# A change to a kernel

A Trainium2 kernel in raw Bass. Each change is traced through the code before it is run; then its result is given, and at the end why.

## The inputs

From the reference program:

~~~python
kernel_name = 'mk_conv_preact_d1_conv_nhwc128_34a615'
_drawn_inputs = setup_inputs
def setup_inputs(seed: int = 0):
    np.random.seed(seed)
    _w = jnp.asarray
    def _rec_inputs():
        import jax
        import jax.numpy as jnp
        _gk = jax.random.key(seed)
        x = -1.904e-05 + 0.9999 * jax.random.normal(jax.random.fold_in(_gk, 1), (8, 200, 288, 128), jnp.float32)
        return x
    x = _rec_inputs()
    def _L0_conv_setup():
        import jax, jax.numpy as jnp
        import numpy as np
        B, N, L, D, K = (8, 200, 288, 128, 128)
        key = jax.random.key(seed)
        ks = jax.random.split(key, 6)
        s = 1.0 / np.sqrt(D)
        return {'X': jax.random.normal(ks[0], (B, N, L, D), dtype=jnp.float32), 'pattern': jax.random.normal(ks[1], (K, D), dtype=jnp.float32), 'Wq': jax.random.normal(ks[2], (D, D), dtype=jnp.float32) * s, 'bq': jax.random.normal(ks[3], (D,), dtype=jnp.float32) * s, 'Wk': jax.random.normal(ks[4], (D, D), dtype=jnp.float32) * s, 'bk': jax.random.normal(ks[5], (D,), dtype=jnp.float32) * s}
    _L0_conv_all = _L0_conv_setup()
    _L0_conv_in = {k: v for k, v in _L0_conv_all.items() if k in ('pattern', 'Wq', 'bq', 'Wk', 'bk', )}
    del _L0_conv_all
    return {
        "x": x,
        "L0_conv_pattern": _L0_conv_in["pattern"],
        "L0_conv_Wq": _L0_conv_in["Wq"],
        "L0_conv_bq": _L0_conv_in["bq"],
        "L0_conv_Wk": _L0_conv_in["Wk"],
        "L0_conv_bk": _L0_conv_in["bk"],
    }
def setup_inputs(seed=0):
    import zlib
    import numpy as np
    out = dict(_drawn_inputs(seed))
    spreads = {}
    factors = {'L0_conv_bq': 4.64, 'L0_conv_bk': 8.0}
    for name, (base, spread) in spreads.items():
        noise = np.random.default_rng([zlib.crc32(name.encode()), seed]).standard_normal(out[name].shape)
        drawn = base * np.exp(spread * noise) if base else spread * noise
        out[name] = jnp.asarray(drawn.astype(out[name].dtype))
    for name, factor in factors.items():
        out[name] = (out[name] * factor).astype(out[name].dtype)
    return out
~~~

## The kernel

This version passes the check below.

~~~python
from contextlib import ExitStack
import concourse.bass as bass
from concourse import mybir
ALU = mybir.AluOpType
ACT = mybir.ActivationFunctionType
F32 = mybir.dt.float32
AX_X = mybir.AxisListType.X
P = 128
TILES = 3
GROUP_CHUNK = 3
CHUNK_T = TILES * GROUP_CHUNK
SLAB_CHUNKS = 5
SLABS = 10
SLAB_BUFS = 6
PAIRS = SLABS // 2
HELD_FROM = 7
CHUNKS = SLABS * SLAB_CHUNKS
HELD = (SLABS - HELD_FROM) * SLAB_CHUNKS
AGAIN = CHUNKS - HELD
XBUFS = 5
STEPS = CHUNKS * GROUP_CHUNK
NG = 32
EPS = 1e-5
RING = 3
BANKS = 2
LOWEST = -3.0e38
TURN_LAG = 3
MIX_LAG = 4
RECIP_LAG = 3
STATS_STEPS = 134
SUM_AT, MEAN_AT, SQUARES_AT, MOMENTS_AT, SCALE_AT = 137, 139, 142, 144, 147
POOL_VARIANCES_AT, POOL_SQUARES_AT, POOL_RSTD_AT = 133, 136, 141
NORM_PE, NORM_DVE, NORM_POOL = 3, 9, 4
def program(nc, x, pattern, Wq, bq, Wk, bk, out):
    B, H, W_, C = x.shape
    K = pattern.shape[0]
    assert C == P and K == P
    tokens = H * W_
    assert tokens == P * CHUNKS * CHUNK_T
    assert AGAIN % XBUFS == 0 and SLABS + SLAB_BUFS >= HELD_FROM + SLABS - HELD_FROM
    CW = C // NG
    W1 = C + 1
    inv_sqrt_d = float(C) ** -0.5
    half_count = 2 * SLAB_CHUNKS * CHUNK_T * CW // 2
    means = PAIRS * 2
    G = B * STEPS
    SPARE = TILES * K
    x_chunks = x.rearrange("b h w c -> (b h w c)").rearrange("(n p f) -> n p f", p=P, f=CHUNK_T * C)
    out_chunks = out.rearrange("b h w c -> (b h w c)").rearrange("(n p f) -> n p f", p=P, f=CHUNK_T * C)
    with ExitStack() as ctx:
        def sb(name, shape, dt=F32):
            return ctx.enter_context(nc.sbuf_tensor(name, shape, dt))
        def sem(name):
            return ctx.enter_context(nc.semaphore(name))
        slab = sb("slab", [P, SLAB_BUFS, SLAB_CHUNKS, CHUNK_T * C])
        x_sb = sb("x_sb", [P, XBUFS, CHUNK_T * C])
        xT_sb = sb("xT_sb", [P, RING, TILES * P])
        shift_sb = sb("shift_sb", [P, RING, TILES * K])
        top = sb("top", [P, RING, TILES])
        prob_sb = sb("prob_sb", [P, RING, TILES * P])
        y_sb = sb("y_sb", [P, RING, TILES * C])
        rsum = sb("rsum", [P, RING, TILES])
        ident = sb("ident", [P, P])
        mean_w = sb("mean_w", [P, P])
        pat_aug = sb("pat_aug", [P, W1])
        Wq_sb = sb("Wq_sb", [P, C])
        Wk_sb = sb("Wk_sb", [P, C])
        bq_sb = sb("bq_sb", [P, 1])
        bk_sb = sb("bk_sb", [P, 1])
        WkT_sb = sb("WkT_sb", [P, P])
        patT_sb = sb("patT_sb", [P, P])
        patkT_sb = sb("patkT_sb", [P, K])
        A_sb = sb("A_sb", [P, K])
        bias_c = sb("bias_c", [P, K])
        M_sb = sb("M_sb", [P, 2, K])
        bias_sb = sb("bias_sb", [P, K])
        stats = sb("stats", [P, NG, PAIRS, 6])
        mean_sum = sb("mean_sum", [P, NG])
        dev = sb("dev", [P, NG, means])
        dev2 = sb("dev2", [P, NG, means])
        spread = sb("spread", [P, NG, means])
        spread_sum = sb("spread_sum", [P, NG])
        by_channel = sb("by_channel", [P, 2, NG, CW])
        neg_mean = sb("neg_mean", [P, 1])
        var_eps = sb("var_eps", [P, 1])
        minus_half = sb("minus_half", [P, 1])
        part_weight = sb("part_weight", [P, NG])
        rstd = sb("rstd", [P, 1])
        def banks(name):
            return ctx.enter_context(nc.psum_tensor(name, [P, BANKS, 512], F32))
        xT_ps = banks("xT_ps")
        logit_ps = banks("logit_ps")
        turn_ps = banks("turn_ps")
        mix_ps = banks("mix_ps")
        x_turned = sem("x_turned")
        x_cols = sem("x_cols")
        logits_ready = sem("logits_ready")
        maxed = sem("maxed")
        shifted = sem("shifted")
        logits_turned = sem("logits_turned")
        probs = sem("probs")
        mixed = sem("mixed")
        recips = sem("recips")
        scaled = sem("scaled")
        added = sem("added")
        x_loaded = [sem(f"x_loaded{i}") for i in range(XBUFS)]
        out_stored = [sem(f"out_stored{i}") for i in range(2)]
        slab_loaded = [sem(f"slab_loaded{i}") for i in range(SLAB_BUFS)]
        pair_used = sem("pair_used")
        consts_loaded = sem("consts_loaded")
        pool_const = sem("pool_const")
        vec_const = sem("vec_const")
        set_pe = sem("set_pe")
        set_dve = sem("set_dve")
        norm_pe = sem("norm_pe")
        norm_dve = sem("norm_dve")
        norm_pool = sem("norm_pool")
        block = ctx.enter_context(nc.Block())
        def wait_group(eng, done, g):
            if g >= 0:
                eng.wait_ge(done, g + 1)
        def input_chunk(a):
            return AGAIN + a if a < HELD else a - HELD
        def chunk_place(b, a):
            if a < HELD:
                return slab[:, (SLABS * b + HELD_FROM + a // SLAB_CHUNKS) % SLAB_BUFS, a % SLAB_CHUNKS, :]
            return x_sb[:, (a - HELD) % XBUFS, :]
        def group_columns(g):
            b, k = divmod(g, STEPS)
            cols = slice(k % GROUP_CHUNK * TILES * C, (k % GROUP_CHUNK + 1) * TILES * C)
            return chunk_place(b, k // GROUP_CHUNK)[:, cols]
        def tile(ap, buf, t, width=P, step=P):
            return ap[:, buf, t * step:t * step + width]
        @block.sync
        def _(sp):
            def load_piece(b, j, i):
                buf = (SLABS * b + j) % SLAB_BUFS
                sp.dma_start(slab[:, buf, i, :],
                             x_chunks[b * CHUNKS + j * SLAB_CHUNKS + i]).then_inc(slab_loaded[buf], 16)
            def wait_pair(b, p):
                sp.wait_ge(pair_used, b * PAIRS + p + 1)
            def load_again(b, i):
                sp.dma_start(x_sb[:, i % XBUFS, :], x_chunks[b * CHUNKS + i]).then_inc(x_loaded[i % XBUFS], 16)
            def wait_stored(w):
                sp.wait_ge(out_stored[w % 2], (w // 2 + 1) * 16)
            for j in range(SLABS):
                if j >= SLAB_BUFS and j % 2 == 0:
                    wait_pair(0, (j - SLAB_BUFS) // 2)
                for i in range(SLAB_CHUNKS):
                    load_piece(0, j, i)
            for i in range(XBUFS):
                load_again(0, i)
            for j in range(3):
                if j != 1:
                    wait_pair(0, (j + SLABS - SLAB_BUFS) // 2)
                for i in range(SLAB_CHUNKS):
                    load_piece(1, j, i)
            def refill(w):
                b, a = divmod(w, CHUNKS)
                if a < HELD:
                    if b + 1 < B:
                        load_piece(b + 1, 3 + a // SLAB_CHUNKS, a % SLAB_CHUNKS)
                else:
                    nxt = a - HELD + XBUFS
                    if nxt < AGAIN:
                        load_again(b, nxt)
                    elif b + 1 < B:
                        load_again(b + 1, nxt - AGAIN)
            def load_ahead(b, a):
                at = a - 2 * SLAB_CHUNKS
                if at < 0 or at >= 7 * SLAB_CHUNKS:
                    return
                j, i = 6 + at // SLAB_CHUNKS, at % SLAB_CHUNKS
                to = b + 1 + j // SLABS
                if to >= B:
                    return
                if i == 0:
                    wait_pair(b + 1, (j - SLAB_BUFS) // 2)
                load_piece(to, j % SLABS, i)
            for w in range(B * CHUNKS):
                b, a = divmod(w, CHUNKS)
                wait_group(sp, added, w * GROUP_CHUNK + GROUP_CHUNK - 1)
                sp.dma_start(out_chunks[b * CHUNKS + input_chunk(a)],
                             chunk_place(b, a)).then_inc(out_stored[w % 2], 16)
                wait_stored(w)
                refill(w)
                load_ahead(b, a)
        @block.gpsimd
        def _(pool):
            pool.memset(part_weight[:, :], 1.0 / half_count).then_inc(pool_const, 1)
            pool.memset(ident[:, :], 0.0).then_inc(pool_const, 1)
            pool.memset(mean_w[:, :], 1.0 / (P * means)).then_inc(pool_const, 1)
            pool.memset(minus_half[:, :], -0.5).then_inc(pool_const, 1)
            pool.wait_ge(pool_const, 4)
            pool.affine_select(out=ident[:, :], in_=ident[:, :], compare_op=ALU.not_equal, fill=1.0,
                               base=0, pattern=[[-1, P]], channel_multiplier=1).then_inc(pool_const, 1)
            def own_variances(b):
                pool.wait_ge(norm_dve, b * NORM_DVE + 1)
                own = stats[:, :, :, :].rearrange("p g s (h f) -> p g (s h) f", f=3)[:, :, :, 2]
                weight = part_weight[:, :].unsqueeze(2).broadcast_to((P, NG, means))
                pool.tensor_tensor(spread[:, :, :], own, weight, ALU.mult).then_inc(norm_pool, 1)
            def squares(b):
                pool.wait_ge(norm_dve, b * NORM_DVE + 3)
                pool.tensor_tensor(dev2[:, :, :], dev[:, :, :], dev[:, :, :], ALU.mult).then_inc(norm_pool, 1)
                pool.wait_ge(norm_pool, b * NORM_POOL + 2)
                pool.tensor_tensor(spread[:, :, :], spread[:, :, :], dev2[:, :, :], ALU.add).then_inc(norm_pool, 1)
            def inverse_std(b):
                pool.wait_ge(norm_dve, b * NORM_DVE + 7)
                pool.tensor_tensor(rstd[:, :], var_eps[:, :], minus_half[:, :], ALU.pow).then_inc(norm_pool, 1)
            own_variances(0)
            squares(0)
            inverse_std(0)
            for g in range(G):
                b, k = divmod(g, STEPS)
                if b + 1 < B:
                    if k == POOL_VARIANCES_AT:
                        own_variances(b + 1)
                    if k == POOL_SQUARES_AT:
                        squares(b + 1)
                    if k == POOL_RSTD_AT:
                        inverse_std(b + 1)
                wait_group(pool, scaled, g)
                pool.tensor_tensor(group_columns(g), group_columns(g), y_sb[:, g % RING, :],
                                   ALU.add).then_inc(added, 1)
        @block.scalar
        def _(act):
            for dst, src in ((Wk_sb[:, :], Wk), (pat_aug[:, 0:C], pattern), (Wq_sb[:, :], Wq),
                             (bq_sb[:, :], bq.rearrange("(p a) -> p a", a=1)),
                             (bk_sb[:, :], bk.rearrange("(p a) -> p a", a=1))):
                act.dma_start(dst, src).then_inc(consts_loaded, 16)
            def evacuate_x(g):
                wait_group(act, logits_ready, g - RING)
                act.wait_ge(x_turned, g + 1)
                act.activation(xT_sb[:, g % RING, :], xT_ps[:, g % BANKS, 0:TILES * P],
                               ACT.Copy).then_inc(x_cols, 1)
            def scale(g):
                wait_group(act, added, g - RING)
                act.wait_ge(recips, g + 1)
                for t in range(TILES):
                    last = act.activation(tile(y_sb, g % RING, t), tile(mix_ps, g % BANKS, t, C, W1),
                                          ACT.Copy, scale=rsum[:, g % RING, t:t + 1])
                last.then_inc(scaled, 1)
            def exponential(g):
                wait_group(act, mixed, g - RING)
                act.wait_ge(logits_turned, g + 1)
                act.activation(prob_sb[:, g % RING, :], turn_ps[:, g % BANKS, 0:TILES * P],
                               ACT.Exp).then_inc(probs, 1)
            for s in range(G + MIX_LAG + 1):
                if s < G:
                    evacuate_x(s)
                if 0 <= s - MIX_LAG - 1 < G:
                    scale(s - MIX_LAG - 1)
                if 0 <= s - TURN_LAG < G:
                    exponential(s - TURN_LAG)
        @block.vector
        def _(dve):
            dve.memset(pat_aug[:, C:W1], 1.0).then_inc(vec_const, 1)
            dve.wait_ge(set_pe, 1)
            dve.tensor_copy(WkT_sb[:, :], xT_ps[:, 0, 0:P]).then_inc(set_dve, 1)
            dve.tensor_copy(patT_sb[:, :], xT_ps[:, 0, P:2 * P]).then_inc(set_dve, 1)
            dve.wait_ge(set_pe, 2)
            dve.tensor_scalar(patkT_sb[:, :], logit_ps[:, 0, 0:K], bk_sb[:, 0:1], None, ALU.add).then_inc(set_dve, 1)
            dve.wait_ge(set_pe, 3)
            dve.tensor_scalar(A_sb[:, :], turn_ps[:, 0, 0:K], inv_sqrt_d, None, ALU.mult).then_inc(set_dve, 1)
            dve.tensor_scalar(bias_c[:, :], turn_ps[:, 0, K:2 * K], inv_sqrt_d, None, ALU.mult).then_inc(set_dve, 1)
            def pair_stats(b, p, group):
                first = (SLABS * b + 2 * p) % SLAB_BUFS
                if group == 0:
                    for j in (2 * p, 2 * p + 1):
                        turn = (SLABS * b + j) // SLAB_BUFS + 1
                        dve.wait_ge(slab_loaded[(SLABS * b + j) % SLAB_BUFS], 16 * SLAB_CHUNKS * turn)
                view = slab[:, first:first + 2].rearrange("p s i (t g e) -> p (s i t) g e", g=NG, e=CW)
                done = dve.bn_stats(stats[:, group, p, :], view[:, :, group, :])
                if group == NG - 1:
                    done.then_inc(pair_used, 1)
            part = stats[:, :, :, :].rearrange("p g s (h f) -> p g (s h) f", f=3)
            def link(b, step, ins):
                ins.then_inc(norm_dve, 1)
                dve.wait_ge(norm_dve, b * NORM_DVE + step)
            def by_channels(b, step, i, s):
                link(b, step, dve.tensor_copy(by_channel[:, i], s[:, :].unsqueeze(2).broadcast_to((P, NG, CW))))
            def sum_of_means(b):
                dve.wait_ge(pair_used, (b + 1) * PAIRS)
                link(b, 1, dve.tensor_reduce(mean_sum[:, :], part[:, :, :, 1], AX_X, ALU.add))
                by_channels(b, 2, 0, mean_sum)
            def deviations(b):
                dve.wait_ge(norm_pe, b * NORM_PE + 1)
                mean = logit_ps[:, MEAN_AT % BANKS, SPARE:SPARE + NG].unsqueeze(2).broadcast_to((P, NG, means))
                link(b, 3, dve.tensor_tensor(dev[:, :, :], part[:, :, :, 1], mean, ALU.subtract))
            def sum_of_squares(b):
                dve.wait_ge(norm_pool, b * NORM_POOL + 3)
                link(b, 4, dve.tensor_reduce(spread_sum[:, :], spread[:, :, :], AX_X, ALU.add))
                by_channels(b, 5, 1, spread_sum)
            def moments(b):
                dve.wait_ge(norm_pe, b * NORM_PE + 2)
                got = logit_ps[:, MOMENTS_AT % BANKS, SPARE:SPARE + 2]
                link(b, 6, dve.tensor_scalar(neg_mean[:, :], got[:, 0:1], -1.0, None, ALU.mult))
                link(b, 7, dve.tensor_scalar(var_eps[:, :], got[:, 1:2], EPS, None, ALU.add))
            def scale_rows(b):
                dve.wait_ge(norm_pool, (b + 1) * NORM_POOL)
                link(b, 8, dve.tensor_scalar(M_sb[:, b % 2, :], A_sb[:, :], rstd[:, 0:1], None, ALU.mult))
            def bias(b):
                dve.wait_ge(norm_pe, b * NORM_PE + 3)
                link(b, 9, dve.tensor_tensor(bias_sb[:, :], logit_ps[:, 0, SPARE:SPARE + K], bias_c[:, :], ALU.add))
            def largest(g):
                for t in range(TILES):
                    own = tile(logit_ps, g % BANKS, t)
                    last = dve.tensor_tensor_reduce(own, own, bias_sb[:, :], 1.0, LOWEST, ALU.add, ALU.max,
                                                    top[:, g % RING, t:t + 1])
                last.then_inc(maxed, 1)
            def shift(g):
                wait_group(dve, logits_turned, g - RING)
                dve.wait_ge(maxed, g + 1)
                dve.tensor_tensor(shift_sb[:, g % RING, :].rearrange("p (t k) -> p t k", t=TILES),
                                  logit_ps[:, g % BANKS, 0:TILES * K].rearrange("p (t k) -> p t k", t=TILES),
                                  top[:, g % RING, :].unsqueeze(2).broadcast_to((P, TILES, K)),
                                  ALU.subtract).then_inc(shifted, 1)
            def reciprocal(g):
                wait_group(dve, scaled, g - RING)
                dve.wait_ge(mixed, g + 1)
                sums = mix_ps[:, g % BANKS, 0:TILES * W1].rearrange("p (t c) -> p t c", t=TILES)[:, :, C]
                dve.reciprocal(rsum[:, g % RING, :], sums).then_inc(recips, 1)
            def stats_due(b, k):
                if b + 1 >= B or k >= STATS_STEPS:
                    return []
                lo, hi = (PAIRS * NG * i // STATS_STEPS for i in (k, k + 1))
                return [divmod(i, NG) for i in range(lo, hi)]
            for p in range(PAIRS):
                for group in range(NG):
                    pair_stats(0, p, group)
            sum_of_means(0)
            deviations(0)
            sum_of_squares(0)
            moments(0)
            scale_rows(0)
            bias(0)
            for g in range(G):
                b, k = divmod(g, STEPS)
                due = stats_due(b, k)
                dve.wait_ge(logits_ready, g + 1)
                if k == 0 and b > 0:
                    bias(b)
                if k == MOMENTS_AT and b + 1 < B:
                    moments(b + 1)
                largest(g)
                for p, group in due[:1]:
                    pair_stats(b + 1, p, group)
                shift(g)
                if g >= RECIP_LAG:
                    reciprocal(g - RECIP_LAG)
                for p, group in due[1:]:
                    pair_stats(b + 1, p, group)
                if b + 1 < B:
                    if k == SUM_AT:
                        sum_of_means(b + 1)
                    if k == MEAN_AT:
                        deviations(b + 1)
                    if k == SQUARES_AT:
                        sum_of_squares(b + 1)
                    if k == SCALE_AT:
                        scale_rows(b + 1)
            for g in range(G - RECIP_LAG, G):
                reciprocal(g)
        @block.tensor
        def _(pe):
            pe.wait_ge(consts_loaded, 16 * 5)
            pe.wait_ge(pool_const, 5)
            pe.wait_ge(vec_const, 1)
            pe.transpose(xT_ps[:, 0, 0:P], Wk_sb[:, :], ident[:, :])
            pe.transpose(xT_ps[:, 0, P:2 * P], pat_aug[:, 0:C], ident[:, :]).then_inc(set_pe, 1)
            pe.wait_ge(set_dve, 2)
            pe.matmul(logit_ps[:, 0, 0:K], WkT_sb[:, :], patT_sb[:, :], start=True, stop=True).then_inc(set_pe, 1)
            pe.wait_ge(set_dve, 3)
            pe.matmul(turn_ps[:, 0, 0:K], Wq_sb[:, :], patkT_sb[:, :], start=True, stop=True)
            pe.matmul(turn_ps[:, 0, K:2 * K], bq_sb[:, :].broadcast_to((P, P)), patkT_sb[:, :],
                      start=True, stop=True).then_inc(set_pe, 1)
            pe.wait_ge(set_dve, 5)
            def mean_product(b):
                pe.wait_ge(norm_dve, b * NORM_DVE + 1)
                pe.matmul(logit_ps[:, MEAN_AT % BANKS, SPARE:SPARE + NG], mean_w[:, :], mean_sum[:, :],
                          start=True, stop=True).then_inc(norm_pe, 1)
            def moment_products(b):
                pe.wait_ge(norm_dve, b * NORM_DVE + 5)
                for i in range(2):
                    last = pe.matmul(logit_ps[:, MOMENTS_AT % BANKS, SPARE + i:SPARE + i + 1],
                                     by_channel[:, i].rearrange("p g e -> p (g e)"),
                                     mean_w[:, 0:1], start=True, stop=True)
                last.then_inc(norm_pe, 1)
            def bias_product(b):
                pe.wait_ge(norm_dve, b * NORM_DVE + 8)
                pe.matmul(logit_ps[:, 0, SPARE:SPARE + K], neg_mean[:, :].broadcast_to((P, P)),
                          M_sb[:, b % 2, :], start=True, stop=True).then_inc(norm_pe, 1)
            def turn_x(g):
                b, k = divmod(g, STEPS)
                a = k // GROUP_CHUNK
                if a >= HELD and k % GROUP_CHUNK == 0:
                    i = a - HELD
                    pe.wait_ge(x_loaded[i % XBUFS], (b * (AGAIN // XBUFS) + i // XBUFS + 1) * 16)
                wait_group(pe, x_cols, g - BANKS)
                x_now = group_columns(g)
                for t in range(TILES):
                    last = pe.transpose(tile(xT_ps, g % BANKS, t), x_now[:, t * C:(t + 1) * C], ident[:, :])
                last.then_inc(x_turned, 1)
            def logits(g):
                b, k = divmod(g, STEPS)
                wait_group(pe, shifted, g - BANKS)
                if b + 1 < B:
                    if k == MEAN_AT:
                        mean_product(b + 1)
                    if k == MEAN_AT + BANKS:
                        pe.wait_ge(norm_dve, (b + 1) * NORM_DVE + 3)
                    if k == MOMENTS_AT:
                        moment_products(b + 1)
                if k == 0 and b > 0:
                    bias_product(b)
                pe.wait_ge(x_cols, g + 1)
                for t in range(TILES):
                    last = pe.matmul(tile(logit_ps, g % BANKS, t), tile(xT_sb, g % RING, t), M_sb[:, b % 2, :],
                                     start=True, stop=True)
                last.then_inc(logits_ready, 1)
            def turn_logits(g):
                wait_group(pe, probs, g - BANKS)
                pe.wait_ge(shifted, g + 1)
                for t in range(TILES):
                    last = pe.transpose(tile(turn_ps, g % BANKS, t), tile(shift_sb, g % RING, t), ident[:, :])
                last.then_inc(logits_turned, 1)
            def mix(g):
                wait_group(pe, scaled, g - BANKS)
                pe.wait_ge(probs, g + 1)
                for t in range(TILES):
                    last = pe.matmul(tile(mix_ps, g % BANKS, t, W1, W1), tile(prob_sb, g % RING, t), pat_aug[:, :],
                                     start=True, stop=True)
                last.then_inc(mixed, 1)
            mean_product(0)
            moment_products(0)
            bias_product(0)
            pe.wait_ge(norm_dve, NORM_DVE)
            for s in range(G + MIX_LAG):
                if s < G:
                    turn_x(s)
                if 0 <= s - 1 < G:
                    logits(s - 1)
                if 0 <= s - TURN_LAG < G:
                    turn_logits(s - TURN_LAG)
                if 0 <= s - MIX_LAG < G:
                    mix(s - MIX_LAG)
_INS = ['x', 'L0_conv_pattern', 'L0_conv_Wq', 'L0_conv_bq', 'L0_conv_Wk', 'L0_conv_bk']
_OUTS = [((8, 200, 288, 128), 'float32')]
def kernel(**inputs):
    import numpy as _np
    import concourse.bacc as _bacc
    from concourse import mybir as _mybir
    from concourse.bass_utils import run_bass_kernel_spmd as _run
    nc = _bacc.Bacc("TRN2", target_bir_lowering=False, num_devices=1)
    arrays, args = {}, []
    for name in _INS:
        a = _np.ascontiguousarray(inputs[name])
        arrays[f"in_{name}_dram"] = a
        args.append(nc.dram_tensor(f"in_{name}_dram", a.shape, _mybir.dt.from_np(a.dtype), kind="ExternalInput").ap())
    for i, (shape, dtype) in enumerate(_OUTS):
        dt = _mybir.dt.from_np(_np.dtype(dtype))
        args.append(nc.dram_tensor(f"out_{i}_dram", shape, dt, kind="ExternalOutput").ap())
    program(nc, *args)
    r = _run(nc, [arrays], core_ids=[0])
    got = tuple(r.results[0][f"out_{i}_dram"] for i in range(len(_OUTS)))
    return got[0]
~~~

## The check

Each version is built for the chip and then run in the instruction-level simulator with its race detector on. The run must end, and the outputs must be finite and agree with the reference within bounds. A version can fail by a data race, a semaphore race, a deadlock, NaN or inf, wrong values, a read of memory that it has not written, or a refusal by the build. The simulator fills memory that was never written with NaN and refuses most reads of bytes that still belong to an earlier tile.

## Change 1, to the kernel above

~~~diff
--- before.py
+++ after.py
@@ -27,6 +27,7 @@
 TURN_LAG = 3
 MIX_LAG = 4
 RECIP_LAG = 3
+STORE_LAG = 7
 STATS_STEPS = 134
 SUM_AT, MEAN_AT, SQUARES_AT, MOMENTS_AT, SCALE_AT = 137, 139, 142, 144, 147
 POOL_VARIANCES_AT, POOL_SQUARES_AT, POOL_RSTD_AT = 133, 136, 141
@@ -179,9 +180,6 @@
                 load_piece(to, j % SLABS, i)
             for w in range(B * CHUNKS):
                 b, a = divmod(w, CHUNKS)
-                wait_group(sp, added, w * GROUP_CHUNK + GROUP_CHUNK - 1)
-                sp.dma_start(out_chunks[b * CHUNKS + input_chunk(a)],
-                             chunk_place(b, a)).then_inc(out_stored[w % 2], 16)
                 wait_stored(w)
                 refill(w)
                 load_ahead(b, a)
@@ -245,9 +243,16 @@
                 act.wait_ge(logits_turned, g + 1)
                 act.activation(prob_sb[:, g % RING, :], turn_ps[:, g % BANKS, 0:TILES * P],
                                ACT.Exp).then_inc(probs, 1)
-            for s in range(G + MIX_LAG + 1):
+            def store(w):
+                b, a = divmod(w, CHUNKS)
+                wait_group(act, added, w * GROUP_CHUNK + GROUP_CHUNK - 1)
+                act.dma_start(out_chunks[b * CHUNKS + input_chunk(a)],
+                              chunk_place(b, a)).then_inc(out_stored[w % 2], 16)
+            for s in range(G + STORE_LAG):
                 if s < G:
                     evacuate_x(s)
+                if s >= STORE_LAG and (s - STORE_LAG) % GROUP_CHUNK == GROUP_CHUNK - 1:
+                    store((s - STORE_LAG) // GROUP_CHUNK)
                 if 0 <= s - MIX_LAG - 1 < G:
                     scale(s - MIX_LAG - 1)
                 if 0 <= s - TURN_LAG < G:
~~~

### Trace

1. Hunks, in order.
   - Constants: `STORE_LAG = 7` is added.
   - SP loop: the wait on `added` and the store that increments `out_stored[w % 2]` leave. `wait_stored(w)`, `refill(w)` and `load_ahead(b, a)` stay.
   - ACT loop: a new `store(w)` waits on `added`, reads `slab` or `x_sb`, writes `out_chunks[...]` and adds 16 to `out_stored[w % 2]`. The loop bound becomes `G + STORE_LAG`, and the store sits between `evacuate_x(s)` and `scale(s - 5)`.

2. Names and legality. G = 8 * 150 = 1200. `input_chunk`, `chunk_place`, `wait_group` and `divmod(w, CHUNKS)` are in scope for the scalar block. A plain fp32 SBUF-to-DRAM copy from ACT is HWDGE, and the preload already issues DMAs from ACT. No buffer is added, so space does not change.

3. Trip counts. The store fires when (s - 7) % 3 == 2, so store(w) is at s = 3w + 9. The first is store(0) at s = 9. The last, w = 399, is at s = 1206, and `range(1207)` includes it. All 400 stores are issued, matching the 400 turns of the SP loop. The extra steps s = 1205 and 1206 run neither `evacuate_x` nor `exponential`. The old bound ended at s = 1204, where `scale(1199)` runs, so no guarded step is duplicated.

4. Does ACT block itself? store(w) waits for `added` >= 3w + 3. Group 3w+2 is scaled at s = 3w + 7, two steps before the store. Pool's add of that group needs `scaled` only, plus its norm work. For the first batch, store(0) at s = 9 needs `added` 3, and `scale(2)` ran at s = 7. The line `scale(s - MIX_LAG - 1)` closes this.

5. Does the x_sb ring block? Chunk a = 20 is loaded by `refill(15)`, after `wait_stored(15)`. store(15) is at s = 54, and the first use of chunk 20 is group 60, so ACT reaches the store before evacuate_x(60). In general chunk w+5 starts at s = 3w + 15, six steps after store(w).

6. Do the slabs block? Slab 3 of batch 1 comes from `refill(0..4)`. DVE first needs it when i = 32 is due, at k = 27. store(4) is at s = 21, and evacuate_x(21) depends on logits 18, hence on shifted 16, before k = 27. Slab 5 needs store(14) at s = 51, against k = 54 for pair 2: evacuate_x(51) needs shifted 46. Slabs 6 and 7 are complete after store(19), s = 66, against k = 81. Slabs 8 and 9 are complete after store(29), s = 96, against k = 108. `load_ahead` waits for pair 0 at a = 10 and pair 1 at a = 20, both finished by k near 53. No cycle appears.

7. The removed SP wait on `added`. SP now overwrites a chunk after `wait_stored(w)`. If that wait really proves store w complete, then `added` >= 3w + 3 held before the store was issued, so Pool, PE and DVE are finished with the bytes. Everything rests on the proof given by `out_stored`.

8. Can other increments meet that wait? The semaphore counts 16 for store 0, then 16 for store 2, then 16 for store 4. `wait_stored(0)` asks `out_stored[0]` >= 16. Before the change, SP passed `wait_stored(w)` before issuing store w+1, so there was one store in flight. Now ACT has no wait on `out_stored` at all. The question is whether store(w+2), at s = 3w + 15, is ordered after SP's wait for store w.

9. Middle trip, w = 20. store(22) is at s = 75, just after evacuate_x(75), which waits for `x_turned` 76. turn_x(75) is the first group of chunk 25 and waits for `x_loaded` of i = 10. That load is issued by `refill(20)`, after `wait_stored(20)`. The order is therefore complete here: SP wait, load, PE, ACT, store(22). The lag of 7 achieves exactly this for chunks in `x_sb`.

10. First trip, w = 0. store(2) is at s = 15, after evacuate_x(15), which is group 15 of chunk 5. Since 5 < HELD = 15, `if a >= HELD and ...` is false, and PE waits for no load: chunk 5 lies in a slab kept from the statistics pass. Step 9's chain is absent.

11. Is there another chain for w = 0? evacuate_x(15) needs logits_ready 13, hence shifted 11. DVE up to that point runs `pair_stats` of pair 0 for batch 1, which waits for slabs 0 and 1. Those pieces are issued before SP's `for w` loop. The first statistics needing `refill(0)` are at k = 27, too late. Pool's adds wait on `scaled` only. Nothing printed orders store(2) after `wait_stored(0)`.

12. Further trips of that kind. Chunks 15 to 19 of batch 0 are also loaded before the loop, so step 9's chain starts only at w = 15. For some w between, slab waits give partial order, but w = 0 and w = 1 have none. Later batches have the same held stretch: their a from 0 to 9 look ahead into slab chunks.

13. Consequence. Stores 0 and 2 can both be in flight on `out_stored[0]`. The ACT queue does not cure this: the Trainium skill's DMA page says completion is not FIFO per issuing engine, and that two DMAs in flight sharing one semaphore can let an early wait pass through the later one's increments. Some of store 2's +1 writes may stand in for missing ones of store 0.

14. The bytes behind it. store(0) reads slab buffer 7 % 6 = 1, piece 0. `refill(0)` calls load_piece(1, 3, 0), whose buffer is 13 % 6 = 1, piece 0: the same bytes. A wait met wrongly would let the load overwrite a chunk still being stored. The data race follows from the unsound semaphore wait, so it ranks second.

15. Weighing. No deadlock, illegal operand or unwritten read turned up. The certain fault is structural: `wait_stored(0)` is unordered with the increment of store(2), on a semaphore both stores share. The expectation is a report of a semaphore race near the start of the first output pass. A data race on slab buffer 1 is the second possibility. A pass would need the checker to treat stores on one queue as completing in order.

Verdict before the run: it fails with a semaphore race (chance of passing: 12 in 100).

### Result

The version failed with a semaphore race.

~~~text
SemaphoreRace: Activation (I-3793) increments semaphore 116:out_stored0 from 16 to 32 and is not ordered after SP (I-127)'s wait for it >= 16, which can be met by Activation (I-3723) (incremented it to 16) and also by this update: on hardware the wait may pass after either.
~~~

## Trying a fix

Steps 8 and 11 found it: I-127 is `wait_stored(0)`, asking 16 of `out_stored0`; I-3723 is store 0 and I-3793 store 2, likely by the counts. `store` must wait for store w-2; its increment then follows those SP counted, for every w on both semaphores.

~~~diff
--- before.py
+++ after.py
@@ -247,4 +247,6 @@
                 b, a = divmod(w, CHUNKS)
                 wait_group(act, added, w * GROUP_CHUNK + GROUP_CHUNK - 1)
+                if w >= 2:
+                    act.wait_ge(out_stored[w % 2], w // 2 * 16)
                 act.dma_start(out_chunks[b * CHUNKS + input_chunk(a)],
                               chunk_place(b, a)).then_inc(out_stored[w % 2], 16)
~~~

Store 2 now waits for 16, which only store 0 can supply; store 4 waits for 32, and so on. Each new increment therefore follows the ones SP counts. ACT waits only for a store it issued six steps earlier, and that DMA needs nothing further from ACT, so no cycle arises. SP still reaches its loads through `added`, the store and `out_stored`. The remaining risk is a second ordering fault that the first report hid. Chance of passing: 90 in 100.

The patched version passed the check.

The run confirms that the race on `out_stored` is gone and that the check finds no second ordering fault behind it; the patched version was not run on a chip. The patch cures the fault and keeps the stores on ACT. It gives up some overlap: at most two stores are in flight, and ACT's later evacuations, scalings and exponentials stand behind the wait for store w-2.

## Why change 1 failed

By the checker's rule, an increment that a `>=` wait did not count, but that could stand in for one it counted, must be ordered after that wait or after the increments it counted. Before the change, SP issued every store and ran `wait_stored(w)` before the next.

A chip can be harmed. By the Trainium skill's DMA page, two DMAs in flight on one semaphore can satisfy a wait early; `refill(0)` could then overwrite bytes that store 0 still reads.

The trace in hindsight. Right cause. Steps 8, 10 and 11 decided it, though step 8 asks for only one of the two safe orders: after SP's wait. The patched version supplies the other, after the increments which that wait counted.

Step 9, "achieves exactly this for chunks in `x_sb`", is false for a = 45 to 49. `refill(45)` loads the bytes for a = 15 of the next batch, yet store(47) at s = 150 follows only evacuate_x(150), a held slab chunk.

Step 12, "For some w between, slab waits give partial order", holds in the first batch for w = 14 alone. `scale(51)`, at s = 56, comes before store(16) at s = 57 and needs `reciprocal(51)`, which DVE runs at k = 54 after its wait for slab 5, hence after `refill(14)`. For w from 0 to 4 the wait at k = 27 comes too late for store(w+2), and for w from 5 to 13 the wait at k = 54 does.

The data race of steps 13 and 14 was not reported; it follows from the same wait, and the patched version lacks it. The result settles that being on one queue does not order store 2's increment after store 0's.

To carry over. When DMAs move to another engine's queue while the waits on their completion stay behind, check that each semaphore's next increment is ordered after the wait for the previous one, or after the increments that wait counted. Test the stretches where data was preloaded, since a refill wait there may be missing or come too late to link the engines.
